# Mamba-style scan block with feature gate, norms and gated feed-forward layer

A Trainium2 kernel in raw Bass, and a series of changes to it. Each change is traced through the code, then its result is given.

The kernel runs eight batches through a selective state-space mixer, a feature-gated mix with a normalisation, and a gated feed-forward layer with a second normalisation. Each compute engine walks the same schedule of 64 slots per iteration, in which the scan of batch `b` overlaps the front part of `b + 1` and the back part of `b - 1`; the middle six iterations are a hardware loop of `TRIPS` trips with two batches each. TensorE writes the PSUM bank `Y` and the work banks `W["A"]`, `W["B"]` and `W["C"]`, while ScalarE fills `dA` and VectorE fills `H`. Counting semaphores order the engines: `reach` turns a batch, a count per batch and an offset into a wait threshold, and `take` makes TensorE wait until a work bank's last reader has finished. The weights are loaded and prepared once, behind `w_loaded` and `w_ready`.

## The inputs

The reference program's inputs, by name, type and shape:

~~~text
L0_attn_x: float32 [8, 512, 256]
L0_attn_in_proj_w: float32 [256, 1024]
L0_attn_conv_w: float32 [512, 1, 4]
L0_attn_conv_b: float32 [512]
L0_attn_x_proj_w: float32 [512, 48]
L0_attn_dt_proj_w: float32 [16, 512]
L0_attn_dt_proj_b: float32 [512]
L0_attn_A_log: float32 [512, 16]
L0_attn_D: float32 [512]
L0_attn_out_proj_w: float32 [512, 256]
L0_attn_fg_w: float32 [256, 256]
L0_attn_fg_b: float32 [256]
L0_ffn_w_gate: int32 [768, 256]
L0_ffn_w_up: int32 [768, 256]
L0_ffn_w_down: int32 [256, 768]
~~~

## The kernel

This version passes the check below.

~~~python
from contextlib import ExitStack
import concourse.bass as bass
from concourse import mybir
F32 = mybir.dt.float32
BF16 = mybir.dt.bfloat16
I32 = mybir.dt.int32
ALU = mybir.AluOpType
ACT = mybir.ActivationFunctionType
BATCH, SEQ, DM = 8, 512, 256
DI, NS, TAPS, RANK = 512, 16, 4, 16
HID = 768
P = 128
NK = DI // P
KM = DM // P
TB = SEQ // P
NC = HID // P
UNITS = NK * NS
EPS = 1e-5
DEQUANT = 1.0 / 127.0
POOL_N = (2, 7, 12)
VEC_N = [n for n in range(NS) if n not in POOL_N]
DBU_RING, PROD_RING = 4, 3
ONE = 1
BC_PARTS = 96
DT_ROW = 96
TRIPS = (BATCH - 2) // 2
class Batch:
    def __init__(self, const, trip=None):
        self.const, self.trip = const, trip
    def __add__(self, d):
        return Batch(self.const + d, self.trip)
    def __sub__(self, d):
        return Batch(self.const - d, self.trip)
    @property
    def parity(self):
        return self.const % 2
    def times(self, per, extra=0):
        if self.trip is None:
            return per * self.const + extra
        return self.trip * (2 * per) + (per * self.const + extra)
def reach(eng, sem, b, per, extra):
    if per * b.const + extra <= 0:
        assert b.trip is None
        return
    eng.wait_ge(sem, b.times(per, extra))
def batches(eng, iteration):
    for c in (-1, 0):
        iteration(Batch(c))
    with eng.Fori(0, TRIPS) as trip:
        for c in (1, 2):
            iteration(Batch(c, trip))
    for c in (BATCH - 1, BATCH):
        iteration(Batch(c))
def has_post(b):
    return b.trip is not None or b.const >= 1
def has_scan(b):
    return b.trip is not None or 0 <= b.const < BATCH
def has_pre(b):
    return b.trip is not None or b.const < BATCH - 1
def build(nc, x, xT, in_w, conv_w, conv_b, xp_w, dt_w, dt_b, a_log, d_skip, out_w, fg_w, fg_b,
          gate_wT, up_wT, down_wT, ident, eye3, out):
    ctx = ExitStack()
    with ctx:
        def sb(name, shape, dt=F32):
            return ctx.enter_context(nc.sbuf_tensor(name, shape, dt))
        def ps(name):
            return ctx.enter_context(nc.psum_tensor(name, [P, SEQ], F32))
        def sem(name):
            return ctx.enter_context(nc.semaphore(name))
        Win = sb("Win", [P, KM, 2 * DI])
        Wxp = sb("Wxp", [P, NK, BC_PARTS + RANK])
        Wout = sb("Wout", [P, NK, DM])
        Wfg = sb("Wfg", [P, KM, DM])
        FgB = sb("FgB", [1, DM])
        Wgate = sb("Wgate", [P, KM, HID])
        Wup = sb("Wup", [P, KM, HID])
        Wdown = sb("Wdown", [P, NC, DM])
        Id = sb("Id", [P, P])
        Eye3 = sb("Eye3", [BC_PARTS, 2 * NS])
        SelDt = sb("SelDt", [P, 2 * NS, P], BF16)
        Sel = SelDt[0:BC_PARTS, :, :]
        Wdt = SelDt[:, 0:2 * DI // P, :].rearrange("p r c -> p (r c)").bitcast(F32)
        DiagD = sb("DiagD", [P, NK, P])
        ConvW = sb("ConvW", [P, NK, TAPS])
        ConvB = sb("ConvB", [P, NK])
        Dcol = sb("Dcol", [P, NK])
        NegA = sb("NegA", [P, NK, NS])
        Ones = sb("Ones", [1, P])
        MinusHalf = sb("MinusHalf", [P, TB])
        Eps = sb("Eps", [P, 2, TB])
        XT = sb("XT", [P, 2, KM, SEQ])
        XN = sb("XN", [P, TB, DM])
        Bc = sb("Bc", [P, NS, SEQ])
        Cc = sb("Cc", [P, NS, SEQ])
        Xi = sb("Xi", [P, TAPS - 1 + SEQ])
        U = sb("U", [P, 2, NK, SEQ])
        TanhC = sb("TanhC", [P, SEQ])
        DblS = sb("DblS", [BC_PARTS, SEQ], BF16)
        Dbl = sb("Dbl", [P, SEQ])
        Sp_e = sb("Sp_e", [P, SEQ])
        Sp_ln = sb("Sp_ln", [P, SEQ])
        Sp_fix = sb("Sp_fix", [P, SEQ])
        Sp_relu = sb("Sp_relu", [P, SEQ])
        Dt = sb("Dt", [P, 2, SEQ])
        DtU = sb("DtU", [P, 2, SEQ])
        DBu = sb("DBu", [P, DBU_RING, SEQ])
        Prod = sb("Prod", [P, PROD_RING, SEQ])
        Hs = sb("Hs", [P, SEQ])
        G = sb("G", [P, TB, P])
        Gt = sb("Gt", [P, NK, SEQ])
        TanhF = sb("TanhF", [P, TB, DM])
        X1 = sb("X1", [P, TB, DM])
        Ht = sb("Ht", [P, NC, SEQ])
        Stats1 = sb("Stats1", [P, TB, 6])
        Mv1 = sb("Mv1", [P, TB, 2])
        Rs1 = sb("Rs1", [P, TB])
        Stats2 = sb("Stats2", [P, TB, 6])
        Mv2 = sb("Mv2", [P, TB, 2])
        Rs2 = sb("Rs2", [P, TB])
        X1t = Gt[:, 2:4, :]
        dA = [ps(f"dA{i}") for i in range(2)]
        H = [ps(f"H{i}") for i in range(2)]
        Y = ps("Y")
        W = {name: ps(f"work{name}") for name in "ABC"}
        w_loaded = sem("w_loaded")
        xt_loaded = [sem(f"xt_loaded{i}") for i in range(2)]
        xn_loaded = sem("xn_loaded")
        stored = sem("stored")
        w_ready = sem("w_ready")
        a_ready = sem("a_ready")
        sel_ready = sem("sel_ready")
        xi_done = sem("xi_done")
        xi_copied = sem("xi_copied")
        tap_done = sem("tap_done")
        tanh_c = sem("tanh_c")
        u_ready = sem("u_ready")
        dbl_done = sem("dbl_done")
        split_hi = sem("split_hi")
        rest1 = sem("rest1")
        split_mid = sem("split_mid")
        rest2 = sem("rest2")
        split_lo = sem("split_lo")
        bcB_done, bcC_done = sem("bcB_done"), sem("bcC_done")
        B_ready, C_ready = sem("B_ready"), sem("C_ready")
        v_done = sem("v_done")
        sp_abs = sem("sp_abs")
        sp_e = sem("sp_e")
        sp_ln = sem("sp_ln")
        sp_rounded = sem("sp_rounded")
        sp_lost = sem("sp_lost")
        sp_sum = sem("sp_sum")
        dt_ready = sem("dt_ready")
        dtu_ready = sem("dtu_ready")
        dA_ready = sem("dA_ready")
        dBu_ready = sem("dBu_ready")
        h_ready = sem("h_ready")
        prod_vec = sem("prod_vec")
        prod_pool = sem("prod_pool")
        y_added = sem("y_added")
        z_done = sem("z_done")
        tanh_z = sem("tanh_z")
        silu_z = sem("silu_z")
        g_ready = sem("g_ready")
        gt_done = sem("gt_done")
        gt_copied = sem("gt_copied")
        fg_done = sem("fg_done")
        tanh_f = sem("tanh_f")
        nf_done = sem("nf_done")
        mix_parts = sem("mix_parts")
        mixed = sem("mixed")
        stats1 = sem("stats1")
        mv1 = sem("mv1")
        var1 = sem("var1")
        rs1 = sem("rs1")
        x1_ready = sem("x1_ready")
        x1t_done = sem("x1t_done")
        x1t_copied = sem("x1t_copied")
        gate_done, up_done = sem("gate_done"), sem("up_done")
        tanh_g = sem("tanh_g")
        silu_g = sem("silu_g")
        hid_ready = sem("hid_ready")
        down_done = sem("down_done")
        summed = sem("summed")
        stats2 = sem("stats2")
        mv2 = sem("mv2")
        var2 = sem("var2")
        rs2 = sem("rs2")
        out_ready = sem("out_ready")
        gate_stage = Bc[:, 0:3, :].rearrange("p a b -> p (a b)").bitcast(I32)
        up_stage = Bc[:, 3:6, :].rearrange("p a b -> p (a b)").bitcast(I32)
        down_stage = Bc[:, 6:9, :].rearrange("p a b -> p (a b)").bitcast(I32)
        block = ctx.enter_context(nc.Block())
        @block.sync
        def _(sp):
            def rows(dram, b, count):
                if b.trip is None:
                    return dram[b.times(count):b.times(count) + count, :]
                return dram[bass.ds(sp.snap(b.times(count)), count), :]
            loads = [
                (Win[:, :, :], in_w.rearrange("(k p) n -> p k n", p=P)),
                (ConvW[:, :, :], conv_w.rearrange("(k p) o t -> p k (o t)", p=P)),
                (ConvB[:, :], conv_b),
                (Wxp[:, :, 0:32], xp_w[:, RANK:RANK + 2 * NS].rearrange("(k p) n -> p k n", p=P)),
                (Wxp[:, :, 32:64], xp_w[:, RANK:RANK + 2 * NS].rearrange("(k p) n -> p k n", p=P)),
                (Wxp[:, :, 64:96], xp_w[:, RANK:RANK + 2 * NS].rearrange("(k p) n -> p k n", p=P)),
                (Wxp[:, :, 96:96 + RANK], xp_w[:, 0:RANK].rearrange("(k p) n -> p k n", p=P)),
                (Wdt[DT_ROW:DT_ROW + RANK, :], dt_w),
                (Wdt[DT_ROW + RANK:DT_ROW + RANK + 1, :], dt_b.rearrange("(o n) -> o n", o=1)),
                (NegA[:, :, :], a_log.rearrange("(k p) n -> p k n", p=P)),
                (Dcol[:, :], d_skip),
                (Id[:, :], ident),
                (Eye3[:, :], eye3),
                (Wout[:, :, :], out_w.rearrange("(k p) n -> p k n", p=P)),
                (Wfg[:, :, :], fg_w.rearrange("(k p) n -> p k n", p=P)),
                (FgB[:, :], fg_b.rearrange("(o n) -> o n", o=1)),
                (gate_stage.rearrange("p (k n) -> p k n", k=KM), gate_wT.rearrange("(k p) n -> p k n", p=P)),
                (up_stage.rearrange("p (k n) -> p k n", k=KM), up_wT.rearrange("(k p) n -> p k n", p=P)),
                (down_stage.rearrange("p (k n) -> p k n", k=NC), down_wT.rearrange("(k p) n -> p k n", p=P)),
            ]
            assert len(loads) == LOADS
            def load_xt(b, source):
                sp.dma_start(XT[:, b.parity, :, :], source.rearrange("(k p) t -> p k t", p=P)
                             ).then_inc(xt_loaded[b.parity], 16)
            load_xt(Batch(0), rows(xT, Batch(0), KM * P))
            for dst, src in loads:
                sp.dma_start(dst, src).then_inc(w_loaded, 16)
            def iteration(b):
                if has_scan(b) and has_pre(b):
                    source = rows(xT, b + 1, KM * P)
                    reach(sp, z_done, b - 1, NK, NK)
                    load_xt(b + 1, source)
                if has_scan(b):
                    source = rows(x, b, SEQ)
                    reach(sp, mixed, b - 1, 2, 2)
                    sp.dma_start(XN[:, :, :], source.rearrange("(t p) d -> p t d", p=P)).then_inc(xn_loaded, 16)
                if has_post(b):
                    target = rows(out, b - 1, SEQ)
                    reach(sp, out_ready, b - 1, 1, 1)
                    sp.dma_start(target.rearrange("(t p) d -> p t d", p=P), X1[:, :, :]).then_inc(stored, 16)
            batches(sp, iteration)
            sp.wait_ge(stored, 16 * BATCH + ONE)
        @block.tensor
        def _(pe):
            read_by = {name: None for name in W}
            def take(name, sem, b, per, extra):
                if read_by[name]:
                    before, when, *count = read_by[name]
                    pe.wait_ge(before, when.times(*count))
                read_by[name] = (sem, b, per, extra)
                return W[name]
            def xi(b, j):
                if j == 0:
                    before = 16 * (b.const // 2)
                    pe.wait_ge(xt_loaded[b.parity], before + 16 if b.trip is None else b.trip * 16 + (before + 16))
                bank = take("B" if j == 1 else "A", xi_copied, b, NK, j + 1)
                for k in range(KM):
                    mm = nc.tensor.matmul(bank[:, :], Win[:, k, j * P:(j + 1) * P], XT[:, b.parity, k, :],
                                          start=(k == 0), stop=(k == KM - 1))
                mm.then_inc(xi_done, 1)
            def x_proj(b):
                bank = take("C", rest1, b, 1, 1)
                reach(pe, u_ready, b, NK, NK)
                for k in range(NK):
                    mm = nc.tensor.matmul(bank[0:BC_PARTS + RANK, :], Wxp[:, k, :], U[:, b.parity, k, :],
                                          start=(k == 0), stop=(k == NK - 1))
                mm.then_inc(dbl_done, 1)
            def broadcast(b, n):
                if n == 0:
                    reach(pe, split_lo, b, 1, 1)
                for name, row, done, ready in (("A", n, bcB_done, B_ready), ("B", NS + n, bcC_done, C_ready)):
                    bank = take(name, ready, b, NS, n + 1)
                    nc.tensor.matmul(bank[:, :], Sel[:, row, :], DblS[:, :], start=True, stop=True).then_inc(done, 1)
            def dt_arg(b, k):
                bank = take("C", sp_abs, b, NK, k + 1)
                if k == 0:
                    reach(pe, split_hi, b, 1, 1)
                rows = slice(DT_ROW, DT_ROW + RANK + 1)
                nc.tensor.matmul(bank[:, :], Wdt[rows, k * P:(k + 1) * P], Dbl[rows, :],
                                 start=True, stop=True).then_inc(v_done, 1)
            def z(b, k):
                bank = take("C", silu_z, b, NK, k + 1)
                for t in range(TB):
                    for c in range(KM):
                        mm = nc.tensor.matmul(bank[:, t * P:(t + 1) * P], XT[:, b.parity, c, t * P:(t + 1) * P],
                                              Win[:, c, DI + k * P:DI + (k + 1) * P],
                                              start=(c == 0), stop=(c == KM - 1))
                mm.then_inc(z_done, 1)
            def feature_gate(b, half):
                bank = take("C", tanh_f, b, 2, half + 1)
                for t in range(2):
                    rows = slice((2 * half + t) * P, (2 * half + t + 1) * P)
                    for c in range(KM):
                        nc.tensor.matmul(bank[:, t * DM:(t + 1) * DM], XT[:, b.parity, c, rows], Wfg[:, c, :],
                                         start=(c == 0), stop=False)
                    mm = nc.tensor.matmul(bank[:, t * DM:(t + 1) * DM], Ones[:, :], FgB[:, :], start=False, stop=True)
                mm.then_inc(fg_done, 1)
            def y_skip(b, k):
                if k or has_post(b):
                    reach(pe, g_ready, b, NK, k)
                for t in range(TB):
                    nc.tensor.matmul(Y[:, t * P:(t + 1) * P], U[:, b.parity, k, t * P:(t + 1) * P], DiagD[:, k, :],
                                     start=(t == 0), stop=False, skip_group_check=True)
            def y_add(b, k, n):
                unit = k * NS + n
                if n in POOL_N:
                    reach(pe, prod_pool, b, NK * len(POOL_N), k * len(POOL_N) + POOL_N.index(n) + 1)
                else:
                    reach(pe, prod_vec, b, NK * len(VEC_N), k * len(VEC_N) + VEC_N.index(n) + 1)
                slot = unit % PROD_RING
                for t in range(TB):
                    mm = nc.tensor.matmul(Y[:, t * P:(t + 1) * P], Prod[:, slot, t * P:(t + 1) * P], Id[:, :],
                                          start=False, stop=(n == NS - 1), is_transpose=True,
                                          skip_group_check=True)
                mm.then_inc(y_added, 1)
            def g_transpose(b, k):
                bank = take("C", gt_copied, b, NK, k + 1)
                reach(pe, g_ready, b, NK, k + 1)
                for t in range(TB):
                    mm = nc.tensor.transpose(bank[:, t * P:(t + 1) * P], G[:, t, :], Id[:, :])
                mm.then_inc(gt_done, 1)
            def out_proj(b, t):
                if t == 0:
                    reach(pe, gt_copied, b, NK, NK)
                if t % 2 == 0:
                    take("A", mix_parts, b, 4, t + 2)
                for c in range(NK):
                    mm = nc.tensor.matmul(W["A"][:, (t % 2) * DM:(t % 2 + 1) * DM], Gt[:, c, t * P:(t + 1) * P],
                                          Wout[:, c, :], start=(c == 0), stop=(c == NK - 1))
                if t % 2:
                    mm.then_inc(nf_done, 1)
            def x1_transpose(b, c):
                bank = take("B", x1t_copied, b, KM, c + 1)
                if c == 0:
                    reach(pe, x1_ready, b, 1, 1)
                for t in range(TB):
                    mm = nc.tensor.transpose(bank[:, t * P:(t + 1) * P], X1[:, t, c * P:(c + 1) * P], Id[:, :])
                mm.then_inc(x1t_done, 1)
            def hidden(b, c, name, weights, done, read):
                bank = take(name, read, b, NC, c + 1)
                if c == 0:
                    reach(pe, x1t_copied, b, KM, KM)
                for k in range(KM):
                    mm = nc.tensor.matmul(bank[:, :], weights[:, k, c * P:(c + 1) * P], X1t[:, k, :],
                                          start=(k == 0), stop=(k == KM - 1))
                mm.then_inc(done, 1)
            def down(b, t):
                if t == 0:
                    reach(pe, hid_ready, b, NC, NC)
                if t % 2 == 0:
                    take("C", summed, b, 2, t // 2 + 1)
                for c in range(NC):
                    mm = nc.tensor.matmul(W["C"][:, (t % 2) * DM:(t % 2 + 1) * DM], Ht[:, c, t * P:(t + 1) * P],
                                          Wdown[:, c, :], start=(c == 0), stop=(c == NC - 1))
                if t % 2:
                    mm.then_inc(down_done, 1)
            def iteration(b):
                post, scan, pre = has_post(b), has_scan(b), has_pre(b)
                for s in range(UNITS):
                    k, n = divmod(s, NS)
                    if scan:
                        if n == 0:
                            y_skip(b, k)
                        y_add(b, k, n)
                        if s < 2:
                            broadcast(b, NS - 2 + s)
                    if s == 2 and post:
                        g_transpose(b - 1, NK - 1)
                    if n == 2 and k and scan:
                        g_transpose(b, k - 1)
                    if n == 3 and k < NK - 1 and scan:
                        dt_arg(b, k + 1)
                    if s == 51 and pre:
                        dt_arg(b + 1, 0)
                    if n == 10 and scan:
                        z(b, k)
                    if s in (5, 6, 7, 8) and post:
                        out_proj(b - 1, s - 5)
                    if s in XI_SLOTS and pre:
                        xi(b + 1, XI_SLOTS.index(s))
                    if s in (17, 18) and post:
                        x1_transpose(b - 1, s - 17)
                    if s in GATE_SLOTS and post:
                        hidden(b - 1, GATE_SLOTS.index(s), "A", Wgate, gate_done, silu_g)
                    if s - 2 in GATE_SLOTS and post:
                        hidden(b - 1, GATE_SLOTS.index(s - 2), "B", Wup, up_done, hid_ready)
                    if s == 37 and pre:
                        x_proj(b + 1)
                    if s in (46, 48) and scan:
                        feature_gate(b, (s - 46) // 2)
                    if s in DOWN_SLOTS and post:
                        down(b - 1, DOWN_SLOTS.index(s))
                    if s >= 50 and pre:
                        broadcast(b + 1, s - 50)
            pe.wait_ge(w_loaded, 16 * LOADS)
            pe.wait_ge(w_ready, 1)
            for c in (-1, 0):
                iteration(Batch(c))
            with pe.Fori(0, TRIPS) as trip:
                for name, (sem_, b, *count) in read_by.items():
                    read_by[name] = (sem_, Batch(b.const, trip), *count)
                for c in (1, 2):
                    iteration(Batch(c, trip))
            for name, (sem_, b, *count) in read_by.items():
                read_by[name] = (sem_, Batch(b.const + 2 * (TRIPS - 1)), *count)
            for c in (BATCH - 1, BATCH):
                iteration(Batch(c))
        @block.scalar
        def _(act):
            def xi_copy(b, j):
                reach(act, xi_done, b, NK, j + 1)
                reach(act, tap_done, b, NK * (TAPS - 1), j * (TAPS - 1))
                reach(act, y_added, b - 2, UNITS, UNITS)
                reach(act, dtu_ready, b - 2, NK, NK)
                bank = W["B" if j == 1 else "A"]
                nc.scalar.activation(Xi[:, TAPS - 1:], bank[:, :], ACT.Copy)
                nc.scalar.activation(U[:, b.parity, j, :], bank[:, :], ACT.Identity, bias=ConvB[:, j:j + 1],
                                     scale=ConvW[:, j, TAPS - 1:TAPS]).then_inc(xi_copied, 1)
            def xi_tanh(b, j):
                reach(act, tap_done, b, NK * (TAPS - 1), (j + 1) * (TAPS - 1))
                reach(act, u_ready, b, NK, j)
                nc.scalar.activation(TanhC[:, :], U[:, b.parity, j, :], ACT.Tanh).then_inc(tanh_c, 1)
            def split(b, part):
                if part == 0:
                    reach(act, dbl_done, b, 1, 1)
                    reach(act, bcC_done, b, NS, 0)
                    reach(act, v_done, b, NK, 0)
                    reach(act, split_lo, b, 1, 0)
                    rows = slice(DT_ROW, DT_ROW + RANK)
                    nc.scalar.activation(Dbl[rows, :], W["C"][rows, :], ACT.Copy)
                    nc.scalar.activation(DblS[:, :], W["C"][0:BC_PARTS, :], ACT.Copy).then_inc(split_hi, 1)
                elif part == 1:
                    reach(act, rest1, b, 1, 1)
                    nc.scalar.activation(DblS[32:64, :], Dbl[32:64, :], ACT.Copy)
                    nc.scalar.activation(DblS[64:96, :], Dbl[64:96, :], ACT.Copy).then_inc(split_mid, 1)
                else:
                    reach(act, rest2, b, 1, 1)
                    nc.scalar.activation(DblS[64:96, :], Dbl[64:96, :], ACT.Copy).then_inc(split_lo, 1)
            def bc_copy(b, n):
                last = NK - 1
                reach(act, bcB_done, b, NS, n + 1)
                reach(act, dBu_ready, b - 1, UNITS, last * NS + n + 1)
                nc.scalar.activation(Bc[:, n, :], W["A"][:, :], ACT.Copy).then_inc(B_ready, 1)
                reach(act, bcC_done, b, NS, n + 1)
                if n in POOL_N:
                    reach(act, prod_pool, b - 1, NK * len(POOL_N), last * len(POOL_N) + POOL_N.index(n) + 1)
                else:
                    reach(act, prod_vec, b - 1, NK * len(VEC_N), last * len(VEC_N) + VEC_N.index(n) + 1)
                nc.scalar.activation(Cc[:, n, :], W["B"][:, :], ACT.Copy).then_inc(C_ready, 1)
            def softplus(b, k):
                m = k + 1
                reach(act, v_done, b, NK, m)
                reach(act, dt_ready, b, NK, m - 1)
                nc.scalar.activation(Sp_relu[:, :], W["C"][:, :], ACT.Relu)
                reach(act, sp_lost, b, NK, m - 1)
                reach(act, sp_ln, b, NK, m - 1)
                nc.scalar.activation(Sp_e[:, :], W["C"][:, :], ACT.Abs).then_inc(sp_abs, 1)
                act.wait_ge(sp_abs, b.times(NK, m))
                nc.scalar.activation(Sp_e[:, :], Sp_e[:, :], ACT.Exp, scale=-1.0).then_inc(sp_e, 1)
            def softplus_ln(b, k):
                act.wait_ge(sp_e, b.times(NK, k + 1))
                reach(act, sp_sum, b, NK, k)
                nc.scalar.activation(Sp_ln[:, :], Sp_e[:, :], ACT.Ln, bias=1.0).then_inc(sp_ln, 1)
            def decay(b, k, n):
                unit = k * NS + n
                if n == 0:
                    reach(act, dt_ready, b, NK, k + 1)
                reach(act, h_ready, b, UNITS, unit - 1)
                nc.scalar.activation(dA[unit % 2][:, :], Dt[:, k % 2, :], ACT.Exp,
                                     scale=NegA[:, k, n:n + 1]).then_inc(dA_ready, 1)
            def z_tanh(b, k):
                reach(act, z_done, b, NK, k + 1)
                reach(act, gt_done, b, NK, k)
                nc.scalar.activation(G[:, :, :].rearrange("p t d -> p (t d)"), W["C"][:, :], ACT.Tanh,
                                     scale=0.5).then_inc(tanh_z, 1)
            def gt_copy(b, k):
                reach(act, gt_done, b, NK, k + 1)
                if k < 2:
                    reach(act, nf_done, b, 2, 0)
                else:
                    reach(act, up_done, b, NC, ONE)
                    reach(act, gate_done, b, NC, ONE)
                nc.scalar.activation(Gt[:, k, :], W["C"][:, :], ACT.Copy, scale=0.5).then_inc(gt_copied, 1)
            def fg_tanh(b, half):
                reach(act, fg_done, b, 2, half + 1)
                reach(act, mixed, b, 2, 0)
                nc.scalar.activation(TanhF[:, 2 * half:2 * half + 2, :].rearrange("p t d -> p (t d)"),
                                     W["C"][:, :], ACT.Tanh, scale=0.5).then_inc(tanh_f, 1)
            def x1t_copy(b, c):
                reach(act, x1t_done, b, KM, c + 1)
                reach(act, nf_done, b, 2, 2)
                nc.scalar.activation(X1t[:, c, :], W["B"][:, :], ACT.Copy).then_inc(x1t_copied, 1)
            def gate_tanh(b, c):
                reach(act, gate_done, b, NC, ONE + c + 1)
                reach(act, down_done, b, 2, ONE)
                nc.scalar.activation(Ht[:, c, :], W["A"][:, :], ACT.Tanh, scale=0.5).then_inc(tanh_g, 1)
            def iteration(b):
                post, scan, pre = has_post(b), has_scan(b), has_pre(b)
                for s in range(UNITS):
                    k, n = divmod(s, NS)
                    if scan:
                        decay(b, k, n)
                        if s < 6:
                            bc_copy(b, NS - 6 + s)
                    if s == 7 and post:
                        gt_copy(b - 1, NK - 1)
                    if n == 7 and k and scan:
                        gt_copy(b, k - 1)
                    if n == 8 and k < NK - 1 and scan:
                        softplus(b, k + 1)
                    if n == 10 and k < NK - 1 and scan:
                        softplus_ln(b, k + 1)
                    if s == 56 and pre:
                        softplus(b + 1, 0)
                    if s == 58 and pre:
                        softplus_ln(b + 1, 0)
                    if n == 15 and scan:
                        z_tanh(b, k)
                    if s - 5 in XI_SLOTS and pre:
                        xi_copy(b + 1, XI_SLOTS.index(s - 5))
                    if s - 8 in XI_SLOTS and pre:
                        xi_tanh(b + 1, XI_SLOTS.index(s - 8))
                    if s in (22, 23) and post:
                        x1t_copy(b - 1, s - 22)
                    if s - 5 in GATE_SLOTS and post:
                        gate_tanh(b - 1, GATE_SLOTS.index(s - 5))
                    if s in (42, 44, 46) and pre:
                        split(b + 1, (s - 42) // 2)
                    if s in (51, 53) and scan:
                        fg_tanh(b, (s - 51) // 2)
                    if s >= 54 and pre:
                        bc_copy(b + 1, s - 54)
            act.wait_ge(w_loaded, 16 * LOADS)
            nc.scalar.activation(NegA[:, :, :], NegA[:, :, :], ACT.Exp).then_inc(a_ready, 1)
            act.wait_ge(w_ready, 1)
            batches(act, iteration)
        @block.gpsimd
        def _(pool):
            def lost(b, k):
                reach(pool, sp_rounded, b, NK, k + 1)
                nc.gpsimd.tensor_tensor(Sp_fix[:, :], Sp_e[:, :], Sp_fix[:, :], ALU.subtract).then_inc(sp_lost, 1)
            def log1p(b, k):
                reach(pool, sp_ln, b, NK, k + 1)
                pool.wait_ge(sp_lost, b.times(NK, k + 1))
                nc.gpsimd.tensor_tensor(Sp_fix[:, :], Sp_fix[:, :], Sp_ln[:, :], ALU.add).then_inc(sp_sum, 1)
            def dt_u(b, k):
                reach(pool, dt_ready, b, NK, k + 1)
                reach(pool, u_ready, b, NK, NK)
                reach(pool, dBu_ready, b, UNITS, (k - 1) * NS)
                nc.gpsimd.tensor_tensor(DtU[:, k % 2, :], Dt[:, k % 2, :], U[:, b.parity, k, :],
                                        ALU.mult).then_inc(dtu_ready, 1)
            def drive(b, k, n):
                unit = k * NS + n
                if k == 0:
                    reach(pool, B_ready, b, NS, n + 1)
                if n == 0:
                    pool.wait_ge(dtu_ready, b.times(NK, k + 1))
                reach(pool, h_ready, b, UNITS, unit + 1 - DBU_RING)
                nc.gpsimd.tensor_tensor(DBu[:, unit % DBU_RING, :], DtU[:, k % 2, :], Bc[:, n, :],
                                        ALU.mult).then_inc(dBu_ready, 1)
            def product(b, k, n):
                unit = k * NS + n
                reach(pool, h_ready, b, UNITS, unit + 1)
                if k == 0:
                    reach(pool, C_ready, b, NS, n + 1)
                reach(pool, y_added, b, UNITS, prod_slot_free(unit))
                nc.gpsimd.tensor_tensor(Prod[:, unit % PROD_RING, :], Hs[:, :], Cc[:, n, :],
                                        ALU.mult).then_inc(prod_pool, 1)
            def inverse_std(b, mv, Mv, var, Rs, rs, eps):
                reach(pool, mv, b, TB, TB)
                nc.gpsimd.tensor_tensor(Rs[:, :], Mv[:, :, 1], Eps[:, eps, :], ALU.add).then_inc(var, 1)
                pool.wait_ge(var, b.times(1, 1))
                nc.gpsimd.tensor_tensor(Rs[:, :], Rs[:, :], MinusHalf[:, :], ALU.pow).then_inc(rs, 1)
            def iteration(b):
                post, scan, pre = has_post(b), has_scan(b), has_pre(b)
                for s in range(UNITS):
                    k, n = divmod(s, NS)
                    if scan:
                        drive(b, k, n)
                        if n - 3 in POOL_N:
                            product(b, k, n - 3)
                    if k < NK - 1 and scan:
                        if n == 11:
                            lost(b, k + 1)
                        if n == 12:
                            log1p(b, k + 1)
                        if n == 14:
                            dt_u(b, k + 1)
                    if k == NK - 1 and pre:
                        if n == 11:
                            lost(b + 1, 0)
                        if n == 12:
                            log1p(b + 1, 0)
                        if n == 14:
                            dt_u(b + 1, 0)
                    if s == 16 and post:
                        inverse_std(b - 1, mv1, Mv1, var1, Rs1, rs1, 1)
                    if s == 63 and post:
                        inverse_std(b - 1, mv2, Mv2, var2, Rs2, rs2, 0)
            pool.wait_ge(w_ready, 1)
            batches(pool, iteration)
        @block.vector
        def _(dve):
            def taps(b, j):
                reach(dve, xi_copied, b, NK, j + 1)
                for t in reversed(range(TAPS - 1)):
                    reach(dve, tap_done, b, NK * (TAPS - 1), j * (TAPS - 1) + TAPS - 2 - t)
                    c = U[:, b.parity, j, :]
                    ins = nc.vector.scalar_tensor_tensor(c, Xi[:, t:t + SEQ], ConvW[:, j, t:t + 1], c,
                                                         ALU.mult, ALU.add)
                    ins.then_inc(tap_done, 1)
            def u(b, j):
                reach(dve, tanh_c, b, NK, j + 1)
                c = U[:, b.parity, j, :]
                nc.vector.scalar_tensor_tensor(c, TanhC[:, :], 1.0, c, ALU.add, ALU.mult).then_inc(u_ready, 1)
            def split_rest(b, part):
                if part == 0:
                    reach(dve, split_hi, b, 1, 1)
                    nc.vector.tensor_tensor(Dbl[0:BC_PARTS, :], W["C"][0:BC_PARTS, :], DblS[:, :],
                                            ALU.subtract).then_inc(rest1, 1)
                else:
                    reach(dve, split_mid, b, 1, 1)
                    nc.vector.tensor_tensor(Dbl[64:96, :], Dbl[64:96, :], DblS[64:96, :],
                                            ALU.subtract).then_inc(rest2, 1)
            def rounded(b, k):
                reach(dve, sp_e, b, NK, k + 1)
                reach(dve, dt_ready, b, NK, k)
                nc.vector.tensor_scalar(Sp_fix[:, :], Sp_e[:, :], 1.0, -1.0, ALU.add, ALU.add).then_inc(sp_rounded, 1)
            def dt(b, k):
                reach(dve, sp_sum, b, NK, k + 1)
                reach(dve, dA_ready, b, UNITS, (k - 1) * NS)
                reach(dve, dtu_ready, b, NK, k - 1)
                nc.vector.tensor_tensor(Dt[:, k % 2, :], Sp_fix[:, :], Sp_relu[:, :], ALU.add).then_inc(dt_ready, 1)
            def scan_unit(b, k, n):
                unit = k * NS + n
                reach(dve, dA_ready, b, UNITS, unit + 1)
                reach(dve, dBu_ready, b, UNITS, unit + 1)
                if n in POOL_N:
                    reach(dve, prod_pool, b, NK * len(POOL_N), k * len(POOL_N) + POOL_N.index(n))
                    h = Hs
                else:
                    reach(dve, prod_vec, b, NK * len(VEC_N), vec_count(unit - 1))
                    h = H[unit % 2]
                nc.vector.tensor_tensor_scan(h[:, :], dA[unit % 2][:, :], DBu[:, unit % DBU_RING, :], 0.0,
                                             ALU.mult, ALU.add).then_inc(h_ready, 1)
            def product(b, k, n):
                unit = k * NS + n
                reach(dve, h_ready, b, UNITS, unit + 1)
                if k == 0:
                    reach(dve, C_ready, b, NS, n + 1)
                reach(dve, y_added, b, UNITS, prod_slot_free(unit))
                nc.vector.tensor_tensor(Prod[:, unit % PROD_RING, :], H[unit % 2][:, :], Cc[:, n, :],
                                        ALU.mult).then_inc(prod_vec, 1)
            def z_silu(b, k):
                reach(dve, tanh_z, b, NK, k + 1)
                flat = G[:, :, :].rearrange("p t d -> p (t d)")
                nc.vector.scalar_tensor_tensor(flat, flat, 1.0, W["C"][:, :], ALU.add, ALU.mult).then_inc(silu_z, 1)
            def gated(b, k):
                reach(dve, y_added, b, UNITS, (k + 1) * NS)
                dve.wait_ge(silu_z, b.times(NK, k + 1))
                flat = G[:, :, :].rearrange("p t d -> p (t d)")
                nc.vector.tensor_tensor(flat, Y[:, :], flat, ALU.mult).then_inc(g_ready, 1)
            def mix_terms(b, half):
                if half == 0:
                    dve.wait_ge(xn_loaded, b.times(16, 16))
                    reach(dve, stored, b, 16, ONE)
                rows = slice(2 * half, 2 * half + 2)
                reach(dve, tanh_f, b, 2, half + 1)
                nc.vector.scalar_tensor_tensor(X1[:, rows, :], TanhF[:, rows, :], 3.0, XN[:, rows, :],
                                               ALU.add, ALU.mult).then_inc(mix_parts, 1)
                reach(dve, nf_done, b, 2, half + 1)
                dve.wait_ge(mix_parts, b.times(4, 2 * half + 1))
                nc.vector.scalar_tensor_tensor(TanhF[:, rows, :], TanhF[:, rows, :], -1.0,
                                               W["A"][:, :].rearrange("p (t d) -> p t d", t=2),
                                               ALU.add, ALU.mult).then_inc(mix_parts, 1)
            def mix(b, half):
                rows = slice(2 * half, 2 * half + 2)
                dve.wait_ge(mix_parts, b.times(4, 2 * half + 2))
                nc.vector.tensor_tensor(X1[:, rows, :], X1[:, rows, :], TanhF[:, rows, :],
                                        ALU.subtract).then_inc(mixed, 1)
                statistics(b, half, mixed, Stats1, stats1)
            def statistics(b, half, source, Stats, stats):
                dve.wait_ge(source, b.times(2, half + 1))
                for t in (2 * half, 2 * half + 1):
                    nc.vector.bn_stats(Stats[:, t, :], X1[:, t, :]).then_inc(stats, 1)
            def aggregate(Stats, Mv, mv, half):
                for t in (2 * half, 2 * half + 1):
                    nc.vector.bn_aggr(Mv[:, t, :], Stats[:, t, :]).then_inc(mv, 1)
            def normalize(b, rs, Mv, Rs, ready):
                reach(dve, rs, b, 1, 1)
                for t in range(TB):
                    ins = nc.vector.tensor_scalar(X1[:, t, :], X1[:, t, :], Mv[:, t, 0:1], Rs[:, t:t + 1],
                                                  ALU.subtract, ALU.mult)
                ins.then_inc(ready, 1)
            def gate_silu(b, c):
                reach(dve, tanh_g, b, NC, c + 1)
                nc.vector.scalar_tensor_tensor(Ht[:, c, :], Ht[:, c, :], 1.0, W["A"][:, :],
                                               ALU.add, ALU.mult).then_inc(silu_g, 1)
            def gate_up(b, c):
                reach(dve, up_done, b, NC, ONE + c + 1)
                dve.wait_ge(silu_g, b.times(NC, c + 1))
                nc.vector.tensor_tensor(Ht[:, c, :], W["B"][:, :], Ht[:, c, :], ALU.mult).then_inc(hid_ready, 1)
            def residual(b, half):
                rows = slice(2 * half, 2 * half + 2)
                reach(dve, down_done, b, 2, ONE + half + 1)
                nc.vector.tensor_tensor(X1[:, rows, :], W["C"][:, :].rearrange("p (t d) -> p t d", t=2),
                                        X1[:, rows, :], ALU.add).then_inc(summed, 1)
                statistics(b, half, summed, Stats2, stats2)
            def last_product(b):
                product(b, NK - 1, NS - 1)
            def iteration(b):
                post, scan, pre = has_post(b), has_scan(b), has_pre(b)
                for s in range(UNITS):
                    k, n = divmod(s, NS)
                    if s in (11, 13) and post:
                        reach(dve, stats1, b - 1, TB, s - 9)
                    if s in (57, 60) and post:
                        reach(dve, stats2, b - 1, TB, 2 if s == 57 else 4)
                    if scan:
                        scan_unit(b, k, n)
                    if s in (11, 13) and post:
                        aggregate(Stats1, Mv1, mv1, (s - 11) // 2)
                    if s in (57, 60) and post:
                        aggregate(Stats2, Mv2, mv2, (s - 57) // 3)
                    if s == 0 and post:
                        last_product(b - 1)
                    if scan and s and (s - 1) % NS not in POOL_N:
                        product(b, *divmod(s - 1, NS))
                    if s == 2 and post:
                        gated(b - 1, NK - 1)
                    if n == 2 and k and scan:
                        gated(b, k - 1)
                    if n == 8 and k < NK - 1 and scan:
                        rounded(b, k + 1)
                    if n == 12 and k < NK - 1 and scan:
                        dt(b, k + 1)
                    if s == 56 and pre:
                        rounded(b + 1, 0)
                    if s == 60 and pre:
                        dt(b + 1, 0)
                    if n == 14 and scan:
                        z_silu(b, k)
                    if s in (9, 11) and post:
                        mix_terms(b - 1, (s - 9) // 2)
                    if s in (10, 12) and post:
                        mix(b - 1, (s - 10) // 2)
                    if s == 15 and post:
                        normalize(b - 1, rs1, Mv1, Rs1, x1_ready)
                    if s - 4 in XI_SLOTS and pre:
                        taps(b + 1, XI_SLOTS.index(s - 4))
                    if s - 8 in XI_SLOTS and pre:
                        u(b + 1, XI_SLOTS.index(s - 8))
                    if s - 4 in GATE_SLOTS and post:
                        gate_silu(b - 1, GATE_SLOTS.index(s - 4))
                    if s - 5 in GATE_SLOTS and post:
                        gate_up(b - 1, GATE_SLOTS.index(s - 5))
                    if s in (41, 44) and pre:
                        split_rest(b + 1, (s - 41) // 3)
                    if s in (56, 59) and post:
                        residual(b - 1, (s - 56) // 3)
                    if s == 63 and post:
                        normalize(b - 1, rs2, Mv2, Rs2, out_ready)
            nc.vector.memset(Xi[:, 0:TAPS - 1], 0.0)
            nc.vector.memset(Ones[:, :], 1.0).then_inc(stored, ONE)
            nc.vector.memset(MinusHalf[:, :], -0.5).then_inc(down_done, ONE)
            nc.vector.memset(Eps[:, 0, :], EPS).then_inc(gate_done, ONE)
            nc.vector.memset(Eps[:, 1, :], 4 * EPS).then_inc(up_done, ONE)
            nc.vector.memset(Dbl[DT_ROW:P, :], 1.0)
            dve.wait_ge(w_loaded, 16 * LOADS)
            nc.vector.tensor_scalar(ConvW[:, :, :], ConvW[:, :, :], 0.5, None, ALU.mult)
            nc.vector.tensor_scalar(ConvB[:, :], ConvB[:, :], 0.5, None, ALU.mult)
            nc.vector.tensor_copy(Sel[:, :, :], Eye3[:, :].unsqueeze(2).broadcast_to([BC_PARTS, 2 * NS, P]))
            for k in range(NK):
                nc.vector.tensor_scalar(DiagD[:, k, :], Id[:, :], Dcol[:, k:k + 1], None, ALU.mult)
            nc.vector.tensor_scalar(Wgate[:, :, :].rearrange("p k n -> p (k n)"), gate_stage, DEQUANT, None, ALU.mult)
            nc.vector.tensor_scalar(Wup[:, :, :].rearrange("p k n -> p (k n)"), up_stage, DEQUANT, None, ALU.mult)
            nc.vector.tensor_scalar(Wdown[:, :, :].rearrange("p k n -> p (k n)"), down_stage, DEQUANT, 0.5,
                                    ALU.mult, ALU.mult)
            dve.wait_ge(a_ready, 1)
            nc.vector.tensor_scalar(NegA[:, :, :], NegA[:, :, :], -1.0, None, ALU.mult).then_inc(w_ready, 1)
            dve.wait_ge(w_ready, 1)
            batches(dve, iteration)
LOADS = 19
XI_SLOTS = [9, 12, 15, 19]
GATE_SLOTS = [22 + 4 * c for c in range(NC)]
DOWN_SLOTS = [52, 53, 55, 56]
def vec_count(units):
    whole, part = divmod(units, NS)
    return whole * len(VEC_N) + sum(n < part for n in VEC_N)
def prod_slot_free(unit):
    if unit >= PROD_RING:
        return unit + 1 - PROD_RING
    last = max(v for v in range(UNITS) if v % PROD_RING == unit)
    return last + 1 - UNITS
def kernel(**inputs):
    import numpy as np
    import concourse.bacc as bacc
    from concourse.bass_utils import run_bass_kernel_spmd
    a = {n.replace("L0_attn_", "").replace("L0_ffn_", ""): np.asarray(v) for n, v in inputs.items()}
    eye = np.eye(P, dtype=np.float32)
    eye_bc = np.eye(2 * NS, dtype=np.float32)
    arrays = {
        "x": a["x"].reshape(BATCH * SEQ, DM),
        "xT": a["x"].transpose(0, 2, 1).reshape(BATCH * DM, SEQ),
        "in_w": a["in_proj_w"],
        "conv_w": a["conv_w"],
        "conv_b": a["conv_b"].reshape(NK, P).T,
        "xp_w": a["x_proj_w"],
        "dt_w": a["dt_proj_w"],
        "dt_b": a["dt_proj_b"],
        "a_log": a["A_log"],
        "d_skip": a["D"].reshape(NK, P).T,
        "out_w": a["out_proj_w"],
        "fg_w": a["fg_w"],
        "fg_b": a["fg_b"],
        "gate_wT": a["w_gate"].T,
        "up_wT": a["w_up"].T,
        "down_wT": a["w_down"].T,
        "ident": eye,
        "eye3": np.concatenate([eye_bc, eye_bc, eye_bc]),
    }
    nc = bacc.Bacc("TRN2", target_bir_lowering=False, num_devices=1)
    args = {}
    for name, v in arrays.items():
        arrays[name] = np.ascontiguousarray(v)
        args[name] = nc.dram_tensor(f"in_{name}", v.shape, mybir.dt.from_np(v.dtype), kind="ExternalInput").ap()
    out = nc.dram_tensor("out_dram", (BATCH * SEQ, DM), F32, kind="ExternalOutput").ap()
    build(nc, *args.values(), out)
    r = run_bass_kernel_spmd(nc, [{f"in_{n}": v for n, v in arrays.items()}], core_ids=[0])
    return r.results[0]["out_dram"].reshape(BATCH, SEQ, DM)
~~~

## The check

Each version is built for the chip and then run in the instruction-level simulator with its race detector on. The run must end, and the outputs must be finite and agree with the reference within bounds. A version can fail by a data race (a PSUM bank conflict among them), a semaphore race, a deadlock, NaN or inf, wrong values, a read of memory that it has not written, or a refusal by the build. The simulator fills memory that was never written with NaN and refuses most reads of bytes that still belong to an earlier tile.

## Change 1, to the kernel above

~~~diff
--- before.py
+++ after.py
@@ -69,6 +69,7 @@
             return ctx.enter_context(nc.semaphore(name))
         Win = sb("Win", [P, KM, 2 * DI])
         Wxp = sb("Wxp", [P, NK, BC_PARTS + RANK])
+        Wdt = sb("Wdt", [P, DI])
         Wout = sb("Wout", [P, NK, DM])
         Wfg = sb("Wfg", [P, KM, DM])
         FgB = sb("FgB", [1, DM])
@@ -77,9 +78,7 @@
         Wdown = sb("Wdown", [P, NC, DM])
         Id = sb("Id", [P, P])
         Eye3 = sb("Eye3", [BC_PARTS, 2 * NS])
-        SelDt = sb("SelDt", [P, 2 * NS, P], BF16)
-        Sel = SelDt[0:BC_PARTS, :, :]
-        Wdt = SelDt[:, 0:2 * DI // P, :].rearrange("p r c -> p (r c)").bitcast(F32)
+        Sel = sb("Sel", [BC_PARTS, 2 * NS, P], BF16)
         DiagD = sb("DiagD", [P, NK, P])
         ConvW = sb("ConvW", [P, NK, TAPS])
         ConvB = sb("ConvB", [P, NK])
~~~

The change gives `Wdt` and `Sel` an SBUF tensor each, in place of two views of the shared tensor `SelDt`. Two things are to be checked: whether all SBUF tensors, with the added `Wdt` of `[P, DI]` in float32, fit in the usable bytes of a partition, and whether `Wdt[rows, ...]` and `Sel[:, row, :]` still lie on the same partitions as `Dbl[rows, :]` and `DblS`.

`SelDt` is `[P, 2 * NS, P]` in BF16, 8,192 bytes per partition, and `Wdt` was a view inside it. Now `Sel` takes those 8,192 bytes, since a tensor of 96 partitions still reserves its bytes on all 128, and `Wdt` adds 512 × 4 = 2,048. The Trainium skill's SBUF page leaves 224 − 16 = 208 KiB per partition, 212,992 bytes.

In order of allocation, `Win` to `Eps` take 49,424 bytes; `XT`, `XN`, `Bc`, `Cc` 77,824; `Xi` to `Dbl` 23,564; the four `Sp_` tensors 8,192; `Dt` to `Hs` 24,576; `G`, `Gt`, `TanhF`, `X1` 18,432. That is 202,012 before any padding, so no more than 10,980 remain. `Ht`, `[P, NC, SEQ]` in float32, is next and needs 12,288. The budget does not hold.

`Wdt[rows, ...]` and `Dbl[rows, :]` both lie on partitions 96 to 112, and `Sel` and `DblS` both on 0 to 95, so the partitions agree. The allocation of `Ht` still finds too little room, and the build stops there.

Verdict: the build refuses it.

Result: the version was refused by the build.

~~~text
AssertionError: ran out of SBUF while allocating tensor Ht (dt.float32[128, 6, 512]); need 12288B, have 10752B (base=218592, top=229344)
  line 826, in kernel: build(nc, *args.values(), out)
  line 112, in build: Ht = sb("Ht", [P, NC, SEQ])
  line 65, in sb: return ctx.enter_context(nc.sbuf_tensor(name, shape, dt))
~~~

## Change 2, to the kernel above

~~~diff
--- before.py
+++ after.py
@@ -20,7 +20,6 @@
 POOL_N = (2, 7, 12)
 VEC_N = [n for n in range(NS) if n not in POOL_N]
 DBU_RING, PROD_RING = 4, 3
-ONE = 1
 BC_PARTS = 96
 DT_ROW = 96
 TRIPS = (BATCH - 2) // 2
@@ -40,8 +39,9 @@
         return self.trip * (2 * per) + (per * self.const + extra)
 def reach(eng, sem, b, per, extra):
     if per * b.const + extra <= 0:
-        assert b.trip is None
-        return
+        assert b.trip is None or per * b.const + extra == 0
+        if b.trip is None:
+            return
     eng.wait_ge(sem, b.times(per, extra))
 def batches(eng, iteration):
     for c in (-1, 0):
@@ -238,7 +238,7 @@
                     reach(sp, out_ready, b - 1, 1, 1)
                     sp.dma_start(target.rearrange("(t p) d -> p t d", p=P), X1[:, :, :]).then_inc(stored, 16)
             batches(sp, iteration)
-            sp.wait_ge(stored, 16 * BATCH + ONE)
+            sp.wait_ge(stored, 16 * BATCH)
         @block.tensor
         def _(pe):
             read_by = {name: None for name in W}
@@ -477,8 +477,8 @@
                 if k < 2:
                     reach(act, nf_done, b, 2, 0)
                 else:
-                    reach(act, up_done, b, NC, ONE)
-                    reach(act, gate_done, b, NC, ONE)
+                    reach(act, up_done, b, NC, 0)
+                    reach(act, gate_done, b, NC, 0)
                 nc.scalar.activation(Gt[:, k, :], W["C"][:, :], ACT.Copy, scale=0.5).then_inc(gt_copied, 1)
             def fg_tanh(b, half):
                 reach(act, fg_done, b, 2, half + 1)
@@ -490,8 +490,8 @@
                 reach(act, nf_done, b, 2, 2)
                 nc.scalar.activation(X1t[:, c, :], W["B"][:, :], ACT.Copy).then_inc(x1t_copied, 1)
             def gate_tanh(b, c):
-                reach(act, gate_done, b, NC, ONE + c + 1)
-                reach(act, down_done, b, 2, ONE)
+                reach(act, gate_done, b, NC, c + 1)
+                reach(act, down_done, b, 2, 0)
                 nc.scalar.activation(Ht[:, c, :], W["A"][:, :], ACT.Tanh, scale=0.5).then_inc(tanh_g, 1)
             def iteration(b):
                 post, scan, pre = has_post(b), has_scan(b), has_pre(b)
@@ -662,7 +662,7 @@
             def mix_terms(b, half):
                 if half == 0:
                     dve.wait_ge(xn_loaded, b.times(16, 16))
-                    reach(dve, stored, b, 16, ONE)
+                    reach(dve, stored, b, 16, 0)
                 rows = slice(2 * half, 2 * half + 2)
                 reach(dve, tanh_f, b, 2, half + 1)
                 nc.vector.scalar_tensor_tensor(X1[:, rows, :], TanhF[:, rows, :], 3.0, XN[:, rows, :],
@@ -696,12 +696,12 @@
                 nc.vector.scalar_tensor_tensor(Ht[:, c, :], Ht[:, c, :], 1.0, W["A"][:, :],
                                                ALU.add, ALU.mult).then_inc(silu_g, 1)
             def gate_up(b, c):
-                reach(dve, up_done, b, NC, ONE + c + 1)
+                reach(dve, up_done, b, NC, c + 1)
                 dve.wait_ge(silu_g, b.times(NC, c + 1))
                 nc.vector.tensor_tensor(Ht[:, c, :], W["B"][:, :], Ht[:, c, :], ALU.mult).then_inc(hid_ready, 1)
             def residual(b, half):
                 rows = slice(2 * half, 2 * half + 2)
-                reach(dve, down_done, b, 2, ONE + half + 1)
+                reach(dve, down_done, b, 2, half + 1)
                 nc.vector.tensor_tensor(X1[:, rows, :], W["C"][:, :].rearrange("p (t d) -> p t d", t=2),
                                         X1[:, rows, :], ALU.add).then_inc(summed, 1)
                 statistics(b, half, summed, Stats2, stats2)
@@ -760,10 +760,10 @@
                     if s == 63 and post:
                         normalize(b - 1, rs2, Mv2, Rs2, out_ready)
             nc.vector.memset(Xi[:, 0:TAPS - 1], 0.0)
-            nc.vector.memset(Ones[:, :], 1.0).then_inc(stored, ONE)
-            nc.vector.memset(MinusHalf[:, :], -0.5).then_inc(down_done, ONE)
-            nc.vector.memset(Eps[:, 0, :], EPS).then_inc(gate_done, ONE)
-            nc.vector.memset(Eps[:, 1, :], 4 * EPS).then_inc(up_done, ONE)
+            nc.vector.memset(Ones[:, :], 1.0)
+            nc.vector.memset(MinusHalf[:, :], -0.5)
+            nc.vector.memset(Eps[:, 0, :], EPS)
+            nc.vector.memset(Eps[:, 1, :], 4 * EPS)
             nc.vector.memset(Dbl[DT_ROW:P, :], 1.0)
             dve.wait_ge(w_loaded, 16 * LOADS)
             nc.vector.tensor_scalar(ConvW[:, :, :], ConvW[:, :, :], 0.5, None, ALU.mult)
~~~

The change removes `ONE` with its four memset increments and its offsets in wait thresholds, and lets `reach` emit a loop wait whose constant part is zero. Two things are to be checked: whether each wait on `stored`, `down_done`, `gate_done` and `up_done` still names the count its reader needs, the first trip included, and whether `w_ready` orders the memsets of `Ones`, `MinusHalf` and `Eps` before their readers.

`stored` now rises only by 16 per store, `down_done` by 2 per batch, `gate_done` and `up_done` by 6. Every offset fell by the one that the memsets had supplied: `gate_up` waits for 6b + c + 1, `residual` for 2b + half + 1, and the last wait is 128, eight full stores. The offset-0 waits of `mix_terms`, `gt_copy` and `gate_tanh` ask for 16b, 6b and 2b, all earlier batches. In the loop `Batch(1, trip) - 1` has constant 0, so `reach` emits 32, 12 or 4 times `trip`: zero on the first trip, where no earlier batch exists, and the full count later. Outside the loop these three waits have threshold zero only for batch 0, where `reach` returns. Store b is issued after `out_ready` b + 1, which follows the wait for 16b, so no two stores overlap.

The three memset tensors are read by `feature_gate` and `inverse_std`, behind waits for `w_ready`. That increment sits on the last `NegA` instruction, twelve VectorE instructions after the last `Eps` memset in a strict FIFO queue, and it fires on completion. Both places hold.

Verdict: it passes the check.

Result: the version passed the check.

## Change 3, to the kernel above

~~~diff
--- before.py
+++ after.py
@@ -696,7 +696,7 @@
                 nc.vector.scalar_tensor_tensor(Ht[:, c, :], Ht[:, c, :], 1.0, W["A"][:, :],
                                                ALU.add, ALU.mult).then_inc(silu_g, 1)
             def gate_up(b, c):
-                reach(dve, up_done, b, NC, ONE + c + 1)
+                reach(dve, up_done, b, NC, c + 1)
                 dve.wait_ge(silu_g, b.times(NC, c + 1))
                 nc.vector.tensor_tensor(Ht[:, c, :], W["B"][:, :], Ht[:, c, :], ALU.mult).then_inc(hid_ready, 1)
             def residual(b, half):
~~~

The change lowers the `up_done` threshold in `gate_up` from `ONE + c + 1` to `c + 1` and leaves every increment of `up_done` as it was. Two things are to be checked: whether `up_done` reaches the new threshold only after `hidden` has finished chunk `c` in `W["B"]`, and whether `hid_ready` lets `hidden` overwrite `W["B"]` only after `gate_up` has read the finished chunk.

`up_done` receives `ONE` from the memset of `Eps[:, 1, :]` before any batch, then one per chunk from the last matmul of `hidden` with `Wup`. With c chunks of batch b finished it stands at 1 + 6b + c, and `gate_up` now waits for 6b + c + 1. For chunk 0 of the first batch the threshold is 1, which the memset alone meets.

The other wait, `silu_g`, follows `gate_silu` and so shows no TensorE work later than the gate matmuls of slot 22. `gate_up` runs in VectorE's slot 27, behind `product` of unit 26, whose `y_added` threshold is 24: `y_add` of unit 23. The `Wup` matmuls of chunk 0 stand in slot 24, after the four of unit 24. Nothing orders them before the read of `W["B"]`.

`hid_ready` is raised by that same `gate_up`, so it no longer shows that a finished chunk was read. VectorE can read `W["B"]` while TensorE writes it; the Trainium skill's PSUM page states that the hardware does not arbitrate such a pair, so the access is a bank collision.

Verdict: it fails with a data race.

Result: the version failed with a data race.

~~~text
PsumBankConflict: PSUM bank conflict (core 0): DVE READ(workB) and the earlier PE WRITE(workB) both use PSUM bank 6, partitions 0-31, and nothing orders them: the earlier instruction is PE instruction #583 and engine DVE is only synchronized with PE instructions through #577. Two engines may not access one 2048-byte PSUM bank within the same 32-partition quadrant at the same time, reads included and whether or not their bytes overlap (here partitions 0-127 on PE and 0-127 on DVE): the bank is one single-ported RAM per partition and the hardware does not arbitrate. On trn2 the NEFF runs to completion and NRT reports TRAINIUM_NC_ERROR_TYPE_PSUM_COLLISION (NRT_EXEC_COMPLETED_WITH_ERR, code 1004), a colliding read can return corrupted data and a colliding Activation or DVE write is mostly dropped; measured for every pairing of a PE write, an Activation read or write and a DVE read or write in one block, clean across quadrants and across banks. Order the two with a semaphore wait, or put them on different banks. (neuron-cc's scheduler fences such pairs, in a pass concourse does not run; Tile serializes the accesses to each PSUM bank.)
[cut]
~~~
